# A change to a kernel

A Trainium2 kernel in Tile for eight cores. Each change is traced through the code before it is run; then its result is given, and at the end why.

## The inputs

From the reference program:

~~~python
kernel_name = 'mk_macaron_d1_jaxref_r8_2745a8'
_drawn_inputs = setup_float32
def setup_float32(seed: int=0):
    np.random.seed(seed)
    _w = jnp.asarray
    def _L0_attn_setup():
        import jax, jax.numpy as jnp
        import numpy as np
        import math
        HIDDEN = 256
        NUM_HEADS = 16
        HEAD_SIZE = HIDDEN // NUM_HEADS
        BATCH = 2
        SEQ = 256
        key = jax.random.key(0)
        k_x, k_wq, k_bq, k_wo, k_bo = jax.random.split(key, 5)
        scale_in = 1.0 / math.sqrt(HIDDEN)
        return {'x': jax.random.normal(k_x, (BATCH, SEQ, HIDDEN), dtype=jnp.float32), 'Wqkv': jax.random.normal(k_wq, (HIDDEN, 3 * HIDDEN), dtype=jnp.float32) * scale_in, 'bqkv': jax.random.normal(k_bq, (3 * HIDDEN,), dtype=jnp.float32) * 0.01, 'Wo': jax.random.normal(k_wo, (HIDDEN, HIDDEN), dtype=jnp.float32) * scale_in, 'bo': jax.random.normal(k_bo, (HIDDEN,), dtype=jnp.float32) * 0.01}
    _L0_attn_in = _L0_attn_setup()
    def _L0_ffn_setup():
        import jax, jax.numpy as jnp
        import numpy as np
        HIDDEN = 256
        N_EXPERTS = 8
        N_SHARED = 2
        TOP_K = 2
        MOE_FF = 176
        SHARED_FF = N_SHARED * MOE_FF
        SCALE = 2.5
        BATCH, SEQ = (2, 128)
        key = jax.random.key(0)
        ks = jax.random.split(key, 8)
        s = 0.02
        return {'hidden_states': jax.random.normal(ks[0], (BATCH, SEQ, HIDDEN), jnp.float32), 'gate_w': jax.random.normal(ks[1], (N_EXPERTS, HIDDEN), jnp.float32) * s, 'shared_wg': jax.random.normal(ks[2], (SHARED_FF, HIDDEN), jnp.float32) * s, 'shared_wu': jax.random.normal(ks[3], (SHARED_FF, HIDDEN), jnp.float32) * s, 'shared_wd': jax.random.normal(ks[4], (HIDDEN, SHARED_FF), jnp.float32) * s, 'exp_wg': jax.random.normal(ks[5], (N_EXPERTS, MOE_FF, HIDDEN), jnp.float32) * s, 'exp_wu': jax.random.normal(ks[6], (N_EXPERTS, MOE_FF, HIDDEN), jnp.float32) * s, 'exp_wd': jax.random.normal(ks[7], (N_EXPERTS, HIDDEN, MOE_FF), jnp.float32) * s}
    _L0_ffn_in = _L0_ffn_setup()
    _d = {'L0_attn_x': _L0_attn_in['x'], 'L0_attn_Wqkv': _L0_attn_in['Wqkv'], 'L0_attn_bqkv': _L0_attn_in['bqkv'], 'L0_attn_Wo': _L0_attn_in['Wo'], 'L0_attn_bo': _L0_attn_in['bo'], 'L0_ffn_gate_w': _L0_ffn_in['gate_w'], 'L0_ffn_shared_wg': _L0_ffn_in['shared_wg'], 'L0_ffn_shared_wu': _L0_ffn_in['shared_wu'], 'L0_ffn_shared_wd': _L0_ffn_in['shared_wd'], 'L0_ffn_exp_wg': _L0_ffn_in['exp_wg'], 'L0_ffn_exp_wu': _L0_ffn_in['exp_wu'], 'L0_ffn_exp_wd': _L0_ffn_in['exp_wd']}
    _x0 = _d['L0_attn_x']
    _d['L0_attn_x'] = jax.random.normal(jax.random.fold_in(jax.random.key(0), 1), (4, 512, 256), dtype=_x0.dtype)
    del _x0
    return _d
def setup_float32(seed=0):
    import zlib
    import numpy as np
    out = dict(_drawn_inputs(seed))
    spreads = {}
    factors = {'L0_attn_bqkv': 4.878,
     'L0_attn_bo': 5.872,
     'L0_ffn_gate_w': 8.569,
     'L0_ffn_shared_wg': 2.893,
     'L0_ffn_shared_wu': 2.862,
     'L0_ffn_shared_wd': 2.857,
     'L0_ffn_exp_wg': 2.721,
     'L0_ffn_exp_wu': 2.692,
     'L0_ffn_exp_wd': 2.679}
    for name, (base, spread) in spreads.items():
        noise = np.random.default_rng([zlib.crc32(name.encode()), seed]).standard_normal(out[name].shape)
        drawn = base * np.exp(spread * noise) if base else spread * noise
        out[name] = jnp.asarray(drawn.astype(out[name].dtype))
    for name, factor in factors.items():
        out[name] = (out[name] * factor).astype(out[name].dtype)
    return out
def setup_inputs():
    return {k: jnp.asarray(v).astype(jnp.bfloat16) for k, v in setup_float32(0).items()}
~~~

## The kernel

This version passes the check below.

~~~python
import contextlib
import numpy as np
import ml_dtypes
import concourse.bass as bass
import concourse.tile as tile
from concourse import mybir
from concourse.kernels.custom_comms.operand import DstId, remote_transfer
from concourse.libnrt import (
    PhysicalAddress,
    get_dma_mask_from_physical,
    logical_to_physical_core_id,
)
from concourse.masks import make_identity
F32 = mybir.dt.float32
BF = mybir.dt.bfloat16
ALU = mybir.AluOpType
ACT = mybir.ActivationFunctionType
AX = mybir.AxisListType
PSUM = bass.MemoryType.PSUM
LNEXP = "natural_log_exp_and_others"
NODE = 128
FF = 1408
FFT = 1760
NCH = 14
def input_shard_spec():
    return {"L0_attn_x": (("core_a", "core_b"), None, None)}
def _target(arm, rank):
    lg = arm.logical - arm.logical % 8 + rank
    ph = logical_to_physical_core_id(lg, arm.node_id_4, trn_type="TRN2")
    src = arm.pa.phys
    return PhysicalAddress.from_phys(ph), get_dma_mask_from_physical(src, ph)
def kernel(tc: tile.TileContext, ins: dict, outs: list) -> None:
    nc = tc.nc
    v, s, g, t, sy = nc.vector, nc.scalar, nc.gpsimd, nc.tensor, nc.sync
    out = outs[0]
    x_in = ins["L0_attn_x"]
    jreg = sy.partition_id() % 2
    u = np.arange(64)
    m = np.zeros((2, 128, 64), np.float32)
    for j in range(2):
        m[j, 0:64] = u[:, None] <= u[None, :]
        m[j, 64:128] = (u[:, None] <= u[None, :]) if j == 1 else (u[:, None] < u[None, :])
    mask_d = nc.inline_tensor(m.astype(ml_dtypes.bfloat16), name="maskc")
    f = np.zeros((2, 128, 2, 2, 128), np.float32)
    for j in range(2):
        for kb in range(2):
            f[j, 64 * kb : 64 * kb + 64, 0, kb] = m[j].T
        f[j, 64:128, 0, 0] = 1.0
    f[:, :, 1] = -40000.0 * (1.0 - f[:, :, 0])
    full_d = nc.inline_tensor(f, name="maskq")
    with (
        tc.tile_pool(name="const", bufs=1) as cp,
        tc.tile_pool(name="big", bufs=1) as bp,
        tc.tile_pool(name="work", bufs=3) as wk,
        tc.tile_pool(name="ps", bufs=1, space=PSUM) as ps,
    ):
        def p_tile(dt=F32):
            return ps.tile([128, 512 if dt == F32 else 1024], dt, name="ps", tag="P", bufs=7)
        def run(*gens):
            gens = list(gens)
            while gens:
                gens = [q for q in gens if next(q, gens) is not gens]
        st_ = contextlib.ExitStack()
        E = mybir.EngineType
        st_.enter_context(tc.manual_schedule(engines={E.Activation, E.PE, E.DVE, E.Pool}))
        s.preload_act_table(ACT.Silu)
        dum = cp.tile([128, 512], BF, name="dum")
        v.memset(dum[:].bitcast(F32), 0.0)
        def warm(n):
            for _ in range(n):
                t.matmul(po[:, 272:512], lhsT=dum[:, 0:128], rhs=dum[:, 0:240], start=True, stop=True)
        def warm_p(n):
            P = p_tile()
            for _ in range(n):
                t.matmul(P[:], lhsT=dum[:, 0:128], rhs=dum[:], start=True, stop=True)
        po = ps.tile([128, 512], F32, name="po", tag="O", bufs=1)
        warm(27)
        idf = cp.tile([128, 128], F32, name="idf")
        make_identity(nc, idf[:])
        idb = cp.tile([128, 128], BF, name="idb")
        v.tensor_copy(out=idb[:], in_=idf[:])
        ones = cp.tile([128, 128], BF, name="ones")
        v.memset(ones[:], 1.0)
        mhalf = cp.tile([128, 1], F32, name="mhalf")
        v.memset(mhalf[:], -0.5)
        tops = []
        for i in range(6):
            top = cp.tile([128, 8], F32, name=f"top{i}")
            v.memset(top[:], -1.0)
            tops.append(top)
        x0 = bp.tile([128, 2, 256], BF, name="x0")
        sy.dma_start(
            out=x0[:],
            in_=x_in[0].rearrange("(k p j) d -> j p k d", k=2, p=128)[bass.ds(jreg, 1)],
        )
        gw = cp.tile([8, 256], BF, name="gw")
        s.dma_start(out=gw[:], in_=ins["L0_ffn_gate_w"][:, :])
        wS, wE = {}, {}
        for nm in ("wg", "wu"):
            wS[nm] = bp.tile([128, 2, 384], BF, name=nm + "S")
            wE[nm] = bp.tile([128, 2, FF], BF, name=nm + "E")
            v.memset(wS[nm][:, :, 352:], 0.0)
        for nm in ("wg", "wu"):
            sy.dma_start_transpose(out=wS[nm][:, :, 0:352], in_=ins["L0_ffn_shared_" + nm][:, :])
        for nm in ("wg", "wu"):
            sy.dma_start_transpose(
                out=wE[nm][:], in_=ins["L0_ffn_exp_" + nm].rearrange("e f d -> (e f) d")
            )
        wdn = bp.tile([128, 8, 2, 176], BF, name="wdn")
        sy.dma_start(out=wdn[:], in_=ins["L0_ffn_exp_wd"].rearrange("e (p r) f -> p e (r f)", r=2))
        sdn = bp.tile([128, 2, 352], BF, name="sdn")
        sy.dma_start(out=sdn[:], in_=ins["L0_ffn_shared_wd"].rearrange("(p r) f -> p r f", r=2))
        wqkv = bp.tile([128, 2, 768], BF, name="wqkv")
        sy.dma_start(out=wqkv[:], in_=ins["L0_attn_Wqkv"].rearrange("(k p) f -> p k f", p=128))
        wo = bp.tile([128, 2, 256], BF, name="wo")
        sy.dma_start(out=wo[:], in_=ins["L0_attn_Wo"].rearrange("(k p) f -> p k f", p=128))
        brow = cp.tile([1, 768], BF, name="brow")
        sy.dma_start(out=brow[:], in_=ins["L0_attn_bqkv"].rearrange("(o f) -> o f", o=1))
        bo = cp.tile([1, 256], BF, name="bo")
        sy.dma_start(out=bo[:], in_=ins["L0_attn_bo"].rearrange("(o f) -> o f", o=1))
        mask = cp.tile([128, 64], BF, name="mask")
        sy.dma_start(out=mask[:], in_=mask_d[bass.ds(jreg, 1)].rearrange("o p f -> (o p) f"))
        qw = bp.tile([128, 2, 2, 16, 32], BF, name="qw")
        g.memset(qw[:].bitcast(F32), 0.0)
        Vp = bp.tile([128, 4, 16, 17], BF, name="Vp")
        v.memset(Vp[:, :, :, 16:17], 1.0)
        bpad = cp.tile([1, 2, 16, 32], BF, name="bpad")
        v.memset(bpad[:].bitcast(F32), 0.0)
        wdT = bp.tile([128, NCH, 256], BF, name="wdT")
        v.memset(wdT[96:128, 2, :].bitcast(F32), 0.0)
        pta = bp.tile([128, 2, 4, 2, 256], BF, name="pta")
        ptb = bp.tile([128, 4, 4, 512], BF, name="ptb")
        v.memset(pta[:, :, :, :, 0:64].rearrange("p a j z f -> p (a j z) f"), 0.0)
        v.memset(ptb[:, :, :, 0:64].rearrange("p a j f -> p (a j) f"), 0.0)
        gwT = cp.tile([128, 2, 8], F32, name="gwT")
        gsum = cp.tile([8, 1], F32, name="gsum")
        gwc = cp.tile([8, 256], F32, name="gwc")
        s.activation(out=gwc[:], in_=gw[:], func=ACT.Copy, scale=-1.0 / 256, accum_out=gsum[:])
        s.activation(out=gwc[:], in_=gw[:], func=ACT.Identity, bias=gsum[:], scale=1.0)
        p = p_tile()
        for k in range(2):
            t.transpose(p[:, k * 8 : k * 8 + 8], gwc[:, k * 128 : (k + 1) * 128], idf[0:8, 0:8])
        s.copy(out=gwT[:], in_=p[:, 0:16].rearrange("p (k e) -> p k e", k=2))
        def norm(x, xn, rs=None):
            st = wk.tile([128, 6], F32, name="st")
            mv = wk.tile([128, 2], F32, name="mv")
            if rs is None:
                rs = wk.tile([128, 1], F32, name="rs")
            v.bn_stats(out=st[:], in_=x)
            v.bn_aggr(out=mv[:], in_=st[:])
            v.tensor_scalar(out=rs[:], in0=mv[:, 1:2], scalar1=1e-5, scalar2=None, op0=ALU.add)
            g.tensor_tensor(out=rs[:], in0=rs[:], in1=mhalf[:], op=ALU.pow)
            yield
            v.tensor_scalar(out=xn, in0=x, scalar1=mv[:, 0:1], scalar2=rs[:], op0=ALU.subtract, op1=ALU.mult)
        def raw_logits(x, out, cp32=s.copy):
            bf = x.dtype == BF
            p = p_tile(BF if bf else F32)
            for k in range(2):
                t.transpose(p[:, k * 128 : (k + 1) * 128], x[:, k * 128 : (k + 1) * 128], (idb if bf else idf)[:])
            x32 = wk.tile([128, 2, 128], F32, name="x32")
            cp32(out=x32[:], in_=p[:, 0:256].rearrange("p (k f) -> p k f", k=2))
            yield
            p = p_tile()
            for k in range(2):
                t.matmul(p[:, 0:8], lhsT=x32[:, k, :], rhs=gwT[:, k, :], start=(k == 0), stop=(k == 1))
            out.append(p[:, 0:8])
        def norm_t(x, xT, out):
            rs = wk.tile([128, 1], F32, name="rs")
            xn = wk.tile([128, 256], BF, name="xn")
            yield from norm(x, xn[:], rs)
            p = p_tile(BF)
            for k in range(2):
                t.transpose(p[:, k * 128 : (k + 1) * 128], xn[:, k * 128 : (k + 1) * 128], idb[:])
            yield
            v.tensor_copy(out=xT, in_=p[:, 0:256].rearrange("p (k f) -> p k f", k=2))
            out.append(rs)
        def logits_silu(out):
            sl = wk.tile([128, 8], F32, name="sl")
            s.activation(out=sl[:], in_=out[0], func=ACT.Silu, scale=out[1][:])
            out.append(sl)
        def each(n, shape, dt, nm):
            return [wk.tile(shape, dt, name=f"{nm}{i}") for i in range(n)]
        def route_steps(lg, w16s):
            n = len(lg)
            r = range(n)
            sc, m8, rest = (each(n, [128, 8], F32, nm) for nm in ("sc", "m8", "rest"))
            den, w, w16 = each(n, [128, 1], F32, "den"), each(n, [128, 8], F32, "w"), each(n, [128, 8, 16], BF, "w16")
            tp = [tops.pop() for _ in r]
            yield
            for i in r:
                v.tensor_scalar(
                    out=sc[i][:], in0=lg[i][0], scalar1=lg[i][1][:], scalar2=1e-30, op0=ALU.mult, op1=ALU.add
                )
            yield
            for i in r:
                v.reciprocal(out=sc[i][:], in_=sc[i][:])
            yield
            for i in r:
                v.tensor_tensor(out=sc[i][:], in0=sc[i][:], in1=lg[i][2][:], op=ALU.mult)
            yield
            for i in r:
                v.max(out=m8[i][:], in_=sc[i][:])
            yield
            for i in r:
                v.tensor_copy(out=tp[i][:, 0:2], in_=m8[i][:, 0:2])
                v.tensor_scalar(
                    out=den[i][:], in0=m8[i][:, 0:1], scalar1=m8[i][:, 1:2], scalar2=1e-20, op0=ALU.add, op1=ALU.add
                )
            yield
            for i in r:
                v.match_replace(out=rest[i][:], in_to_replace=tp[i][:], in_values=sc[i][:], imm_value=0.0)
                v.reciprocal(out=den[i][:], in_=den[i][:])
            yield
            for i in r:
                v.tensor_tensor(out=w[i][:], in0=sc[i][:], in1=rest[i][:], op=ALU.subtract)
            yield
            for i in r:
                v.tensor_scalar(
                    out=w16[i][:],
                    in0=w[i][:].unsqueeze(2).broadcast_to((128, 8, 16)),
                    scalar1=den[i][:],
                    scalar2=1.25,
                    op0=ALU.mult,
                    op1=ALU.mult,
                )
            w16s.extend(w16)
        def route(lg):
            w16 = []
            run(route_steps(lg, w16))
            return w16
        def spread(w16, wb):
            p = p_tile(BF)
            n = len(w16)
            for i in range(n):
                t.transpose(p[:, i * 128 : (i + 1) * 128], w16[i][:].rearrange("p e i -> p (e i)"), idb[:])
            v.tensor_copy(out=wb, in_=p[:, 0 : n * 128])
        def prep_d():
            wdr = bp.tile([128, 2, FF], BF, name="wdr")
            for r in range(2):
                s.copy(out=wdr[:, r, :].rearrange("p (e f) -> p e f", e=8), in_=wdn[:, :, r, :])
            yield
            for c0 in (3, 7, 11, 0):
                cs = range(c0, {0: 3, 3: 7, 7: 11, 11: 14}[c0])
                p = p_tile(BF)
                for c in cs:
                    for r in range(2):
                        o = ((c - c0) * 2 + r) * 128
                        if c < 3:
                            n = min(128, 352 - c * 128)
                            src = sdn[:, r, c * 128 : c * 128 + n]
                        else:
                            n = 128
                            src = wdr[:, r, c - 3 : FF : 11]
                        t.transpose(p[0:n, o : o + 128], src, idb[:])
                for c in ([0, 1], [2]) if c0 == 0 else (list(cs),):
                    n = 96 if c == [2] else 128
                    src = p[0:n, (c[0] - c0) * 256 : (c[-1] + 1 - c0) * 256].rearrange(
                        "p (c r d) -> p c r d", r=2, d=128
                    )
                    dst = wdT[0:n, c[0] : c[-1] + 1, :].rearrange("p c (d r) -> p c r d", r=2)
                    if c0 == 0:
                        v.tensor_scalar(out=dst, in0=src, scalar1=0.5, scalar2=None, op0=ALU.mult)
                    else:
                        s.copy(out=dst, in_=src)
                yield
        ORDER = (*range(3, NCH), 0, 1, 2)
        def w_chunk(nm, c, k):
            if c < 3:
                return wS[nm][:, k, c * 128 : (c + 1) * 128]
            return wE[nm][:, k, c - 3 : FF : 11]
        def mm_chunks(wn, cs, xT, n):
            P = p_tile()
            for i, c in enumerate(cs):
                for k in range(2):
                    t.matmul(
                        P[:, i * n : (i + 1) * n], lhsT=w_chunk(wn, c, k), rhs=xT[:, k, :], start=(k == 0), stop=(k == 1)
                    )
            return P
        def weigh(sg, cs, wb, n, eng=v):
            i0 = sum(c < 3 for c in cs)
            if i0 < len(cs):
                eng.tensor_tensor(
                    out=sg[:, i0 : len(cs), :],
                    in0=sg[:, i0 : len(cs), :],
                    in1=wb.unsqueeze(1).broadcast_to((128, len(cs) - i0, n)),
                    op=ALU.mult,
                )
        def down(hc, x, xo, pd_=None):
            if pd_ is None:
                pd_ = p_tile()
            for i, c in enumerate(ORDER):
                t.matmul(pd_[:, 0:256], lhsT=hc(c), rhs=wdT[:, c, :], start=(i == 0), stop=(i == NCH - 1))
            yield
            v.tensor_tensor(out=xo, in0=pd_[:, 0:256], in1=x, op=ALU.add)
        def ffn(xT, wb, hs, pool=()):
            q = []
            def mats():
                for ti in range(4):
                    cs = range(4 * ti, min(4 * ti + 4, NCH))
                    n = len(cs)
                    sg, u = (wk.tile([128, 4, 128], BF, name=nm, bufs=5) for nm in ("sg", "u"))
                    P = mm_chunks("wg", cs, xT, 128)
                    s.activation(out=sg[:, 0:n, :].rearrange("p i f -> p (i f)"), in_=P[:, 0 : n * 128], func=ACT.Silu)
                    yield
                    P = mm_chunks("wu", cs, xT, 128)
                    s.copy(out=u[:, 0:n, :].rearrange("p i f -> p (i f)"), in_=P[:, 0 : n * 128])
                    q.append((cs, sg, u))
                    yield
            def prods():
                for ti in range(4):
                    cs, sg, u = q[ti]
                    n = len(cs)
                    h = wk.tile([128, 4, 128], BF, name=f"h{ti}", bufs=2)
                    v.tensor_tensor(out=h[:, 0:n, :], in0=sg[:, 0:n, :], in1=u[:, 0:n, :], op=ALU.mult)
                    hs.append(h)
                    yield
            def weighs():
                for ti in range(4):
                    weigh(hs[ti], q[ti][0], wb, 128, g if ti in pool else v)
                    yield
            return mats(), prods(), weighs()
        def steps(q, n):
            for _ in range(n):
                next(q, None)
        def ffn_all(f):
            m, h, w = f
            for _ in range(4):
                steps(m, 2)
                steps(h, 1)
                steps(w, 1)
        bcol = cp.tile([128, 8], F32, name="bcol")
        bob = cp.tile([128, 256], F32, name="bob")
        bvc = cp.tile([128, 2], BF, name="bvc")
        def prep_q():
            for qk in range(2):
                g.tensor_copy(
                    out=qw[:, :, qk, :, 0:16],
                    in_=wqkv[:, :, qk * 256 : (qk + 1) * 256].rearrange("p k (h n) -> p k h n", h=16),
                )
            g.tensor_copy(
                out=bpad[:, :, :, 0:16], in_=brow[:, 0:512].rearrange("o (q h n) -> o q h n", q=2, h=16)
            )
        def prep_b():
            pb = p_tile()
            bpv = bpad[:].rearrange("o q h n -> o (q h n)")
            for c in range(8):
                t.matmul(
                    pb[:, c : c + 1], lhsT=bpv[:, c * 128 : (c + 1) * 128], rhs=ones[0:1, 0:1], start=True, stop=True
                )
            for c in range(2):
                t.matmul(
                    pb[:, 8 + c : 9 + c],
                    lhsT=brow[:, 512 + c * 128 : 512 + (c + 1) * 128],
                    rhs=ones[0:1, 0:1],
                    start=True,
                    stop=True,
                )
            s.copy(out=bcol[:], in_=pb[:, 0:8])
            s.copy(out=bvc[:], in_=pb[:, 8:10])
        def prep_o():
            pb3 = p_tile()
            for c in range(2):
                t.matmul(
                    pb3[:, 0:256],
                    lhsT=bvc[:, c : c + 1].broadcast_to((128, 128)),
                    rhs=wo[:, c, :],
                    start=(c == 0),
                    stop=False,
                )
            t.matmul(pb3[:, 0:256], lhsT=ones[0:1, :], rhs=bo[:], start=False, stop=True)
            s.copy(out=bob[:], in_=pb3[:, 0:256])
        x1 = [bp.tile([128, 256], F32, name=f"x1{b}") for b in range(2)]
        x2 = [bp.tile([128, 256], F32, name=f"x2{b}") for b in range(2)]
        xT2 = [bp.tile([128, 2, 128], BF, name=f"xTb{b}") for b in range(2)]
        xTp = [bp.tile([128, 2, 128], BF, name=f"xTp{b}") for b in range(2)]
        def norm2(b):
            xn = wk.tile([128, 256], BF, name="xnb")
            yield from norm(x1[b][:], xn[:])
            yield
            p = p_tile(BF)
            for k in range(2):
                t.transpose(p[:, k * 128 : (k + 1) * 128], xn[:, k * 128 : (k + 1) * 128], idb[:])
            v.tensor_copy(out=xT2[b][:], in_=p[:, 0:256].rearrange("p (k f) -> p k f", k=2))
        def send2(b, cc):
            for arm in tc.SwitchCoreId([mybir.EngineType.Pool], n=4 * NODE):
                pa, mk = _target(arm, (arm.logical % 8) ^ 1)
                assert mk == 0xFFFF, mk
                cc.remote_dma(
                    xTp[b][:], xT2[b][:], remote_sem=cc.sems[b], pid=pa.pnc, routing_id=pa.rid, dma_engine_mask=mk
                )
            cc.wait_inc(cc.sems[b], 16, acquire=[xTp[b][:]])
        qT = [bp.tile([128, 4, 128], BF, name=f"qT{b}") for b in range(2)]
        kT = [bp.tile([128, 4, 2, 2, 64], BF, name=f"kT{b}") for b in range(2)]
        oT = [bp.tile([128, 2, 128], BF, name=f"oT{b}") for b in range(2)]
        def proj(b, peer):
            qwv = qw[:].rearrange("p k q h n -> p k q (h n)")
            src = (xTp if peer else xT2)[b]
            for qk in (1,) if peer else (0, 1):
                P = p_tile()
                for c in range(4):
                    for k in range(2):
                        t.matmul(
                            P[:, c * 128 : (c + 1) * 128],
                            lhsT=qwv[:, k, qk, c * 128 : (c + 1) * 128],
                            rhs=src[:, k, :],
                            start=(k == 0),
                            stop=(k == 1),
                        )
                pin = P[:].rearrange("p (c f) -> p c f", c=4)
                bias = bcol[:, 4 * qk : 4 * qk + 4].unsqueeze(2).broadcast_to((128, 4, 128))
                if qk:
                    for c in range(0, 4, 2):
                        v.tensor_tensor(
                            out=kT[b][:, c : c + 2, :, peer, :],
                            in0=pin.rearrange("p c (k f) -> p c k f", k=2)[:, c : c + 2],
                            in1=bias.rearrange("p c (k f) -> p c k f", k=2)[:, c : c + 2],
                            op=ALU.add,
                        )
                        if c == 0:
                            yield
                elif b == 0:
                    for c in range(4):
                        s.activation(
                            out=qT[b][:, c, :], in_=pin[:, c, :], func=ACT.Identity, bias=bcol[:, c : c + 1], scale=1.0
                        )
                else:
                    v.tensor_tensor(out=qT[b][:], in0=pin, in1=bias, op=ALU.add)
                yield
            P = p_tile()
            o = 64 * peer
            for kb in range(2):
                for k in range(2):
                    t.matmul(
                        P[o : o + 64, kb * 256 : (kb + 1) * 256],
                        lhsT=src[:, k, kb * 64 : (kb + 1) * 64],
                        rhs=wqkv[:, k, 512:768],
                        start=(k == 0),
                        stop=(k == 1),
                    )
            v.tensor_copy(
                out=Vp[o : o + 64, 2 * b : 2 * b + 2, :, 0:16],
                in_=P[o : o + 64, :].rearrange("p (k h n) -> p k h n", k=2, h=16),
            )
            yield
        def blk(b, kb):
            return 128 * (2 * b + 1 - kb)
        def smm(dst, b, c, j, kb):
            sl = slice(32 * j, 32 * j + 32)
            q0 = 64 if kb == 2 * b + 1 else 0
            t.matmul(
                dst,
                lhsT=kT[kb // 2][sl, c, kb % 2].rearrange("p o f -> p (o f)"),
                rhs=qT[b][sl, c, q0:128],
                start=True,
                stop=True,
            )
        def causal(pts):
            for pt in pts:
                n = pt.shape[1]
                dg = pt[:, :, 64:192].rearrange("p z (k f) -> p z k f", k=2)
                v.tensor_tensor(
                    out=dg, in0=dg, in1=mask[:].unsqueeze(1).unsqueeze(1).broadcast_to((128, n, 2, 64)), op=ALU.mult
                )
        def att(b, i):
            nz = 2 - b
            w = 256 + 256 * b
            Ps = [p_tile() for _ in range(4)]
            for z in range(nz):
                for kb in range(2 * b + 2):
                    for j in range(4):
                        o = z * w + blk(b, kb) + (64 if kb == 2 * b + 1 else 0)
                        n = 64 if kb == 2 * b + 1 else 128
                        smm(Ps[j][:, o : o + n], b, nz * i + z, j, kb)
            pts = [ptb[:, i, j].unsqueeze(1) if b else pta[:, i, j] for j in range(4)]
            for j in range(4):
                s.activation(
                    out=pts[j][:, :, 64:w],
                    in_=Ps[j][:].rearrange("p (z f) -> p z f", z=nz)[:, :, 64:w],
                    func=ACT.Exp,
                    scale=0.25,
                )
                yield
            out_[b, i] = pts
        out_ = {}
        def att_all(b, i):
            run(att(b, i))
            return out_[b, i]
        def pv0(c, pts):
            pv(0, c, lambda j, kb: pts[j][:, c % 2, blk(0, kb) : blk(0, kb) + 128])
        def pv1(c, pts):
            pv(1, c, lambda j, kb: pts[j][:, 0, blk(1, kb) : blk(1, kb) + 128])
        def pv(b, c, p_of):
            nk = 2 * b + 2
            for j in range(4):
                h = 4 * c + j
                for kb in range(nk):
                    t.matmul(
                        po[:, h * 17 : h * 17 + 17],
                        lhsT=p_of(j, kb),
                        rhs=Vp[:, kb, h, :],
                        start=(kb == 0),
                        stop=(kb == nk - 1),
                        skip_group_check=True,
                    )
        def scale_o(b):
            o3 = po[:, 0:272].rearrange("p (h n) -> p h n", n=17)
            v.reciprocal(out=recs[:, b, :], in_=o3[:, :, 16])
            ob = wk.tile([128, 16, 16], BF, name="ob", bufs=2)
            v.tensor_tensor(
                out=ob[:], in0=o3[:, :, 0:16], in1=recs[:, b, :].unsqueeze(2).broadcast_to((128, 16, 16)), op=ALU.mult
            )
            yield
            p = p_tile(BF)
            for k in range(2):
                t.transpose(
                    p[:, k * 128 : (k + 1) * 128], ob[:].rearrange("p h n -> p (h n)")[:, k * 128 : (k + 1) * 128], idb[:]
                )
            v.tensor_copy(out=oT[b][:], in_=p[:, 0:256].rearrange("p (k f) -> p k f", k=2))
        def in_range():
            cl = wk.tile([128, 32], F32, name="cl", bufs=1)
            r = recs[:].rearrange("p b h -> p (b h)")
            g.tensor_scalar(out=cl[:], in0=r, scalar1=1e-30, scalar2=1e30, op0=ALU.max, op1=ALU.min)
            g.tensor_tensor(out=cl[:], in0=cl[:], in1=r, op=ALU.subtract)
            g.tensor_scalar(out=cl[:], in0=cl[:], scalar1=1e38, scalar2=None, op0=ALU.mult)
            g.tensor_tensor(out=oks[:], in0=cl[:], in1=cl[:], op=ALU.mult)
        def count():
            p = p_tile()
            t.matmul(p[0:1, 0:32], lhsT=ones[:, 0:1], rhs=oks[:], start=True, stop=True)
            s.activation(out=okc[:], in_=p[0:1, 0:32], func=ACT.Copy, accum_out=flag)
        def attend_max(b, fm):
            nk = 2 * b + 2
            w = nk * 128
            for c in range(4):
                pts = []
                for j in range(4):
                    sl = slice(32 * j, 32 * j + 32)
                    P = p_tile()
                    for kb in range(nk):
                        t.matmul(
                            P[:, kb * 128 : (kb + 1) * 128],
                            lhsT=qT[b][sl, c, :],
                            rhs=kT[kb // 2][sl, c, kb % 2].rearrange("p o f -> p (o f)"),
                            start=True,
                            stop=True,
                        )
                    sc = wk.tile([128, 512], F32, name="scm", bufs=2)
                    s.copy(out=sc[:, 0:w], in_=P[:, 0:w])
                    dg = sc[:, w - 256 : w]
                    v.tensor_tensor(out=dg, in0=dg, in1=fm[:, 0, :], op=ALU.mult)
                    v.tensor_tensor(out=dg, in0=dg, in1=fm[:, 1, :], op=ALU.add)
                    mx = wk.tile([128, 1], F32, name="mx", bufs=2)
                    v.reduce_max(out=mx[:], in_=sc[:, 0:w], axis=AX.X)
                    v.tensor_scalar(out=mx[:], in0=mx[:], scalar1=-0.25, scalar2=None, op0=ALU.mult)
                    pm = wk.tile([128, 512], BF, name="pm", bufs=2)
                    s.activation(out=pm[:, 0:w], in_=sc[:, 0:w], func=ACT.Exp, scale=0.25, bias=mx[:])
                    T = p_tile(BF)
                    for kb in range(nk):
                        t.transpose(T[:, kb * 128 : (kb + 1) * 128], pm[:, kb * 128 : (kb + 1) * 128], idb[:])
                    pt = wk.tile([128, 512], BF, name=f"pt{j}", bufs=2)
                    v.tensor_copy(out=pt[:, 0:w], in_=T[:, 0:w])
                    pts.append(pt)
                pv(b, c, lambda j, kb: pts[j][:, kb * 128 : (kb + 1) * 128])
            run(scale_o(b))
        recs = bp.tile([128, 2, 16], F32, name="recs")
        oks = bp.tile([128, 32], BF, name="oks")
        okc = cp.tile([1, 32], F32, name="okc")
        def out_proj(b):
            pw = p_tile()
            for c in range(2):
                t.matmul(pw[:, 0:256], lhsT=oT[b][:, c, :], rhs=wo[:, c, :], start=(c == 0), stop=(c == 1))
            v.tensor_tensor(out=x2[b][:], in0=pw[:, 0:256], in1=x1[b][:], op=ALU.add)
        ev0 = bp.tile([128, 8, 256], BF, name="ev0")
        ev1 = bp.tile([128, 8, 256], BF, name="ev1")
        ev2 = bp.tile([128, 8, 258], BF, name="ev2")
        flag = ev2[0:1, 0, 256:258].bitcast(F32)
        v.memset(ev2[:, :, 256:258].bitcast(F32), 0.0)
        def gather(bufs, sems, cc):
            for arm in tc.SwitchCoreId([mybir.EngineType.Pool], n=4 * NODE):
                pa, mk = _target(arm, 0)
                r = arm.logical % 8
                if r == 0:
                    cc.wait_entry_barrier(synchronizes=[ev[:, 1:, :] for ev in bufs])
                for ev, sem in zip(bufs, sems):
                    if r:
                        cc.remote_dma(
                            ev[:, r, :],
                            ev[:, 0, :],
                            remote_sem=sem,
                            pid=pa.pnc,
                            routing_id=pa.rid,
                            dma_engine_mask=mk,
                        )
                    else:
                        tot = 0
                        for q in range(1, 8):
                            ph = logical_to_physical_core_id(arm.logical + q, arm.node_id_4, trn_type="TRN2")
                            tot += bin(get_dma_mask_from_physical(ph, arm.pa.phys)).count("1")
                        cc.wait_inc(sem, tot, acquire=[ev[:, 1:, :]])
        def store(b, src):
            if src.shape[2] == 256:
                ov = out.rearrange("b (k p j) d -> k p b (j d)", k=2, p=128)[b]
                ei = src.rearrange("p (b j) d -> p b (j d)", j=2)
                for i in range(2):
                    sy.dma_start(out=ov[:, 2 * i : 2 * i + 2], in_=ei[:, 2 * i : 2 * i + 2])
            else:
                ov = out.rearrange("b (k p j) d -> k p b j d", k=2, p=128)[b]
                ei = src[:, :, 0:256].rearrange("p (b j) d -> p b j d", j=2)
                for i in range(4):
                    sy.dma_start(out=ov[:, i], in_=ei[:, i])
        st2 = contextlib.ExitStack()
        xT1 = bp.tile([128, 2, 256], BF, name="xT1")
        wb1 = bp.tile([128, 256], BF, name="wb1")
        sg1 = bp.tile([128, NCH, 256], BF, name="sg1")
        hs1 = bp.tile([128, NCH, 256], BF, name="hs1")
        lg1 = [[], []]
        l1 = [norm_t(x0[:, b, :], xT1[:, :, b * 128 : (b + 1) * 128], lg1[b]) for b in range(2)]
        r1 = [raw_logits(x0[:, b, :], lg1[b]) for b in range(2)]
        for b in range(2):
            next(l1[b])
            next(r1[b])
        run(*r1)
        for b in range(2):
            next(l1[b])
        warm(4)
        run(*l1)
        for b in range(2):
            logits_silu(lg1[b])
        warm(6)
        def pair(i):
            return range(2 * i, 2 * i + 2)
        def two(a, i):
            return a[:, 2 * i : 2 * i + 2, :]
        def gate1(i):
            P = mm_chunks("wg", pair(i), xT1, 256)
            s.activation(out=two(sg1, i).rearrange("p i f -> p (i f)"), in_=P[:], func=ACT.Silu)
        def up1(i):
            P = mm_chunks("wu", pair(i), xT1, 256)
            v.tensor_tensor(
                out=two(hs1, i).rearrange("p i f -> p (i f)"),
                in0=P[:],
                in1=two(sg1, i).rearrange("p i f -> p (i f)"),
                op=ALU.mult,
            )
        gate1(0)
        w16 = route(lg1)
        up1(0)
        for i in range(1, 6):
            gate1(i)
        spread(w16, wb1[:])
        gate1(6)
        for i in range(1, 7):
            weigh(two(sg1, i), pair(i), wb1[:], 256, v if i < 4 else g)
        pd = prep_d()
        for i in range(1, 7):
            up1(i)
            if i == 3:
                next(pd)
        prep_q()
        run(pd)
        s.preload_act_table(ACT.Exp)
        cc = st2.enter_context(
            tc.collective(replica_groups=[list(range(8))], shared_outs=[xTp[0][:], xTp[1][:]], sems=3)
        )
        passed = cc.remote_sem_update_broadcast(cc.sems[2]).ins
        n2 = [norm2(b) for b in range(2)]
        dn = [down(lambda c, o=o: hs1[:, c, o : o + 128], x0[:, b, :], x1[b][:]) for b, o in ((0, 0), (1, 128))]
        next(dn[0])
        run(dn[0])
        next(n2[0])
        prep_b()
        next(dn[1])
        next(n2[0])
        run(dn[1])
        run(n2[0])
        prep_o()
        send2(0, cc)
        next(n2[1])
        pj = proj(0, 0)
        next(pj)
        next(n2[1])
        next(pj)
        pk = proj(0, 1)
        next(pk)
        run(n2[1])
        send2(1, cc)
        cc.wait_inc(cc.sems[2], passed.remote_sem_inc(), acquire=[xTp[1][:]])
        st2.close()
        p0 = att_all(0, 0)
        next(pj)
        next(pk)
        p1 = att_all(0, 1)
        pj1 = proj(1, 0)
        steps(pj1, 3)
        pk1 = proj(1, 1)
        steps(pk1, 2)
        run(pj)
        run(pk)
        causal(p0)
        q0 = att_all(1, 0)
        run(pj1)
        run(pk1)
        q1 = att_all(1, 1)
        for b in range(2):
            g.tensor_tensor(out=x1[b][:], in0=x1[b][:], in1=bob[:], op=ALU.add)
        warm(2)
        pv0(0, p0)
        pv0(1, p0)
        causal(p1)
        q2 = att_all(1, 2)
        warm(2)
        pv0(2, p1)
        pv0(3, p1)
        so = [scale_o(b) for b in range(2)]
        next(so[0])
        causal(q0)
        q3 = att_all(1, 3)
        s.preload_act_table(ACT.Silu)
        warm_p(2)
        run(so[0])
        causal(q1)
        warm_p(1)
        out_proj(0)
        xT3 = [bp.tile([128, 2, 128], BF, name=f"xT3{b}") for b in range(2)]
        wb3 = [bp.tile([128, 128], BF, name=f"wb3{b}") for b in range(2)]
        lg3 = [[], []]
        l3 = [norm_t(x2[b][:], xT3[b][:], lg3[b]) for b in range(2)]
        r3 = [raw_logits(x2[b][:], lg3[b]) for b in range(2)]
        next(l3[0])
        next(r3[0])
        pv1(0, q0)
        causal(q2)
        pv1(1, q1)
        warm(2)
        pv1(2, q2)
        causal(q3)
        run(r3[0])
        next(l3[0])
        next(l3[0], None)
        pv1(3, q3)
        hs = [[], []]
        m, h, w = [
            list(z) for z in zip(*(ffn(xT3[b], wb3[b][:], hs[b], ((1, 2), (1,))[b]) for b in range(2)))
        ]
        logits_silu(lg3[0])
        steps(m[0], 1)
        next(so[1])
        run(so[1])
        steps(m[0], 1)
        out_proj(1)
        next(l3[1])
        in_range()
        steps(m[0], 1)
        next(r3[1])
        w16 = []
        rt = route_steps(lg3[:1], w16)
        steps(m[0], 1)
        steps(rt, 5)
        run(r3[1])
        steps(m[0], 2)
        steps(h[0], 1)
        steps(rt, 2)
        next(l3[1])
        run(rt)
        steps(m[0], 1)
        run(l3[1])
        logits_silu(lg3[1])
        spread(w16, wb3[0][:])
        steps(m[0], 1)
        steps(w[0], 1)
        steps(h[0], 1)
        steps(w[0], 1)
        w16 = []
        rt = route_steps(lg3[1:], w16)
        steps(rt, 3)
        steps(h[0], 1)
        steps(w[0], 1)
        steps(m[1], 2)
        steps(rt, 3)
        steps(h[0], 1)
        run(rt)
        steps(w[0], 1)
        steps(m[1], 4)
        steps(h[1], 1)
        spread(w16, wb3[1][:])
        steps(w[1], 1)
        steps(h[1], 1)
        steps(w[1], 1)
        def down3(b, y, p=None):
            return down(lambda c: hs[b][c // 4][:, c % 4, :], x2[b][:], y, p)
        y0, y1 = ev0[:, 0, :], ev1[:, 0, :]
        y0r = ev2[:, 0, 0:256]
        dn = down3(0, y0, po[:, 0:256])
        next(dn)
        count()
        steps(m[1], 2)
        steps(h[1], 1)
        steps(w[1], 1)
        run(dn)
        cc = st2.enter_context(
            tc.collective(replica_groups=[list(range(8))], shared_outs=[e[:, 1:, :] for e in (ev0, ev1, ev2)], sems=3)
        )
        gather([ev0], cc.sems[0:1], cc)
        with tc.If(sy.partition_id() == 0):
            store(0, ev0[:])
        steps(h[1], 1)
        steps(w[1], 1)
        v.tensor_copy(out=y0r, in_=y0)
        run(down3(1, y1))
        nbad = nc.values_load(
            ev2[0:1, 0, 256:258].bitcast(mybir.dt.int32), skip_runtime_bounds_check_because="only compared with 0"
        )
        with tc.If(nbad != 0, preferred_fallthrough_block=False):
            fm = bp.tile([128, 2, 256], F32, name="fm")
            sy.dma_start(out=fm[:], in_=full_d[bass.ds(jreg, 1)].rearrange("o p z k f -> (o p) z (k f)"))
            s.preload_act_table(ACT.Exp)
            for b in range(2):
                attend_max(b, fm)
                out_proj(b)
            s.preload_act_table(ACT.Silu)
            for b in range(2):
                lg = []
                run(raw_logits(x2[b][:], lg))
                run(norm_t(x2[b][:], xT3[b][:], lg))
                logits_silu(lg)
                spread(route([lg]), wb3[b][:])
            for b in range(2):
                hs[b].clear()
                ffn_all(ffn(xT3[b], wb3[b][:], hs[b]))
                run(down3(b, (y0r, y1)[b]))
        gather([ev1, ev2], cc.sems[1:3], cc)
        fs = cp.tile([1, 8], F32, name="fs")
        fv = ev2[0:1, :, 256:258].bitcast(F32).rearrange("o r f -> o (r f)")
        g.tensor_tensor(out=fs[:, 0:4], in0=fv[:, 0:4], in1=fv[:, 4:8], op=ALU.add)
        g.tensor_tensor(out=fs[:, 4:6], in0=fs[:, 0:2], in1=fs[:, 2:4], op=ALU.add)
        g.tensor_tensor(out=fs[:, 6:7], in0=fs[:, 4:5], in1=fs[:, 5:6], op=ALU.add)
        st_.close()
        with tc.If(sy.partition_id() == 0):
            store(1, ev1[:])
            redo = nc.values_load(
                fs[0:1, 6:7].bitcast(mybir.dt.int32),
                engines=(E.SP,),
                skip_runtime_bounds_check_because="only compared with 0",
            )
            with tc.If(redo != 0, preferred_fallthrough_block=False):
                store(0, ev2[:])
        st2.close()
~~~

## The check

Each version is built for the chip and then run in the instruction-level simulator with its race detector on. The run must end, and the outputs must be finite and agree with the reference within bounds. A version can fail by a data race, a semaphore race, a deadlock, NaN or inf, wrong values, a read of memory that it has not written, or a refusal by the build. The simulator fills memory that was never written with NaN and refuses most reads of bytes that still belong to an earlier tile. Tile gives a tile its slot at its first write; tiles of one tag take their slots in the order in which the code first writes them, while other ready work may be reordered; a deadlock over slots is found when the kernel is built.

## Change 1, to the kernel above

~~~diff
--- before.py
+++ after.py
@@ -237,7 +237,7 @@
         def prep_d():
             wdr = bp.tile([128, 2, FF], BF, name="wdr")
             for r in range(2):
-                s.copy(out=wdr[:, r, :].rearrange("p (e f) -> p e f", e=8), in_=wdn[:, :, r, :])
+                v.tensor_copy(out=wdr[:, r, :].rearrange("p (e f) -> p e f", e=8), in_=wdn[:, :, r, :])
             yield
             for c0 in (3, 7, 11, 0):
                 cs = range(c0, {0: 3, 3: 7, 7: 11, 11: 14}[c0])
@@ -259,7 +259,7 @@
                     )
                     dst = wdT[0:n, c[0] : c[-1] + 1, :].rearrange("p c (d r) -> p c r d", r=2)
                     if c0 == 0:
-                        v.tensor_scalar(out=dst, in0=src, scalar1=0.5, scalar2=None, op0=ALU.mult)
+                        s.mul(dst, src, 0.5)
                     else:
                         s.copy(out=dst, in_=src)
                 yield
@@ -644,16 +644,14 @@
         gate1(0)
         w16 = route(lg1)
         up1(0)
-        for i in range(1, 6):
+        spread(w16, wb1[:])
+        for i in range(1, 7):
             gate1(i)
-        spread(w16, wb1[:])
-        gate1(6)
-        for i in range(1, 7):
             weigh(two(sg1, i), pair(i), wb1[:], 256, v if i < 4 else g)
         pd = prep_d()
         for i in range(1, 7):
             up1(i)
-            if i == 3:
+            if i > 1:
                 next(pd)
         prep_q()
         run(pd)
~~~

### Trace

1. The hunks, in order.
 - `prep_d` head: the two `wdr[:, r, :]` copies from `wdn` move from ScalarE to VectorE, SBUF to SBUF, views [128, 8, 176].
 - `prep_d` tail, `c0 == 0` only: PSUM tile `p` (tag "P") times 0.5 into `wdT` chunks 0 to 2 moves from VectorE to `s.mul(dst, src, 0.5)`.
 - Main body: `spread` moves from after `gate1(5)` to directly after `up1(0)`. The `weigh` loop merges into the `gate1` loop for i = 1..6. This touches tag "P" order, `wb1` and `sg1`.
 - `next(pd)` runs for i = 2..6 instead of only i = 3.

2. Does the VectorE copy have legal operands? `wdr` is [128, 2, 1408], so one r gives 1408 = 8*176 as [128, 8, 176]; `wdn[:, :, r, :]` has the same shape. Both are bf16 in SBUF at partition 0. `wdn` is filled whole by `sy.dma_start(out=wdn[:], ...)` before any `prep_d` step. The readers are the transposes of `wdr[:, r, c - 3 : FF : 11]`, 128 columns each (1408/11); Tile orders PE after the new writer through the tile's access history. Closed.

3. Is `s.mul` legal with these views? For `[0, 1]`, `src` is `p[0:128, 0:512]` as [128, 2, 2, 128] and `dst` is `wdT[0:128, 0:2, :]` as [128, 2, 2, 128]. For `[2]`, n = 96, `src` is `p[0:96, 512:768]` and `dst` is `wdT[0:96, 2:3, :]`. The Trainium skill's PSUM page lets ScalarE read any dtype at element alignment, and the output is in SBUF, so the 4-byte write rule does not apply. The ScalarE page lists multiplying by a constant among its operations. A factor of 0.5 in bf16 gives the value the VectorE form gave. Rows 96..127 of chunk 2 still come from `v.memset(wdT[96:128, 2, :]...)`, disjoint from the new write.

4. Could the activation table be wrong for it? The set in use is Silu's, and `s.preload_act_table(ACT.Exp)` comes after `run(pd)`. The skill says cheap functions such as copy and identity sit in every set, and the neighbouring `s.copy` already needs only that. No fault here.

5. Does `pd` run out under `next(pd)`, which has no default? The generator yields once after the `wdr` copies and once after each of c0 = 3, 7, 11, 0: five yields. i = 2, 3, 4, 5, 6 makes five calls. i = 2 writes `wdr`; i = 3 transposes chunks 3..6; i = 4 chunks 7..10; i = 5 chunks 11..13; i = 6 chunks 0..2. The sixth resume is in `run(pd)`, where `next(q, gens)` returns the default. No StopIteration, and all 14 chunks are written before `down`.

6. Is `wb1` written before every weigh, and is each product taken after its weigh? `w16 = route(lg1)` precedes `up1(0)`, then `spread(w16, wb1[:])` transposes two tiles and writes `p[:, 0:256]` to all 256 columns. Then trip i = 1: Silu writes `sg1` chunks 2, 3; `weigh` has i0 = 1, so only chunk 3 is scaled. i = 3 scales chunks 6, 7 on VectorE; i = 4 and i = 6 use GpSimd, all operands SBUF. `up1(1)` starts only after the loop and reads scaled `sg1`. Chunks 0, 1 in `up1(0)` are shared and unscaled, as the function intends. Values stay.

7. Can the in-order queues and seven "P" slots form a cycle? Up to `up1(0)` nothing moved. The logits tiles are last read in `route_steps`' first scaling and in `logits_silu`, both earlier in program order. From `spread` on, each "P" tile gets its reader issued in the same call: copy, Silu, product, or `prep_d` evacuation. At most one is pending in code order, so any older holder waits only for earlier work.

8. Does any new cross-engine wait point backwards? VectorE at i = 2 holds the `wdr` copies, which wait for the `wdn` DMA alone; that DMA follows the weight transposes on SP and waits for no compute. VectorE's weigh(1) waits on Silu(1), which waits on PE `gate1(1)`, whose slot needs earlier readers only. `up1(4)` waits on GpSimd weigh(4), which waits on Silu(4) and `wb1`. PE transposes at i = 3 wait on the VectorE copies at i = 2. Every arrow goes to an earlier line. Closed.

9. Could PSUM banks collide? Each `p_tile` is 2 KiB, one bank (512 fp32 or 1024 bf16). The `c0 == 0` tile has both readers on ScalarE now, after the PE transposes; Tile inserts those waits. No new allocation appears, so space is unchanged.

10. Weighing: no fault was found. The riskiest new access is the ScalarE scaling of the PSUM tile into `wdT`, closed by matching shapes and the plain constant multiply; the bare `next(pd)` is closed by five yields against five calls. The forecast is a pass.

Verdict before the run: it passes the check (chance of passing: 95 in 100).

### Result

The version passed the check.

## Why change 1 passed

A near version was refused by the build:

~~~text
AssertionError: matmul: the stationary operand (lhsT) lowers to [[2816, 128], [352, 8], [11, 16]], which must be a [K, M] pattern with exactly one free dimension (got 3 dims including the partition dim); slice or rearrange lhsT so its free dims merge (the compiler back end: "RHS AP can only have one free dimension")
~~~

From that version to this one:

~~~diff
--- before.py
+++ after.py
@@ -236,4 +236,8 @@
             v.tensor_copy(out=wb, in_=p[:, 0 : n * 128])
         def prep_d():
+            wdr = bp.tile([128, 2, FF], BF, name="wdr")
+            for r in range(2):
+                v.tensor_copy(out=wdr[:, r, :].rearrange("p (e f) -> p e f", e=8), in_=wdn[:, :, r, :])
+            yield
             for c0 in (3, 7, 11, 0):
                 cs = range(c0, {0: 3, 3: 7, 7: 11, 11: 14}[c0])
@@ -247,5 +251,5 @@
                         else:
                             n = 128
-                            src = wdn[:, :, r, c - 3 : 176 : 11]
+                            src = wdr[:, r, c - 3 : FF : 11]
                         t.transpose(p[0:n, o : o + 128], src, idb[:])
                 for c in ([0, 1], [2]) if c0 == 0 else (list(cs),):
@@ -256,5 +260,5 @@
                     dst = wdT[0:n, c[0] : c[-1] + 1, :].rearrange("p c (d r) -> p c r d", r=2)
                     if c0 == 0:
-                        v.tensor_scalar(out=dst, in0=src, scalar1=0.5, scalar2=None, op0=ALU.mult)
+                        s.mul(dst, src, 0.5)
                     else:
                         s.copy(out=dst, in_=src)
@@ -648,5 +652,5 @@
         for i in range(1, 7):
             up1(i)
-            if i > 2:
+            if i > 1:
                 next(pd)
         prep_q()
~~~

The place most easily broken is the operand of the `prep_d` transposes. `t.transpose(p[0:n, o : o + 128], src, idb[:])` puts `src` in the stationary position, and by the near version's message that operand must be a [K, M] pattern with exactly one free dimension.

The near version sliced `wdn[:, :, r, c - 3 : 176 : 11]` directly. `wdn` is [128, 8, 2, 176], so the row step is 2816, the expert step is 2*176 = 352, and the slice gives 16 elements at step 11: the printed `[[2816, 128], [352, 8], [11, 16]]`. The two free dims could merge only if the expert step were 16*11 = 176; the `r` axis makes it 352.

This version keeps `wdr`, where each r holds the 8*176 = 1408 values contiguously, so `wdr[:, r, c - 3 : FF : 11]` is one free dim of 128 elements at step 11. Moving that copy from `s.copy` to `v.tensor_copy` changes the engine, not the layout.

The yield after the `wdr` copies, which the near version lacks and the kernel above already has, also matters for the count: five yields, and `if i > 1` makes five calls of `next(pd)` (i = 2..6), so no bare `next` meets an exhausted generator. The early `spread` is safe because `route(lg1)` has filled `w16` by then, and `wb1` is written before the first `weigh`.

The trace in hindsight. The forecast was right. Step 2 came nearest to the deciding point: it counted 128 columns (1408/11) in `wdr[:, r, c - 3 : FF : 11]`, but did not name the one-free-dimension limit on a stationary operand, which only the near version's message states. Steps 5 and 6 closed the generator count and the `wb1` order.

Step 7 is false in two clauses. That each "P" tile from `spread` on gets its reader in the same call fails in `down`, which fills `pd_` and yields before its `tensor_tensor`, so after `next(dn[1])` its tile is pending while `next(n2[0])` follows. "At most one is pending in code order" fails in `att`, which fills the four tiles of `Ps = [p_tile() for _ in range(4)]` before the first Exp reads one. Within the changed loops, each tile's reader does come in the same call.

The result settles the doubts about `s.mul` from PSUM and about slot cycles for the build and simulator; a chip run is not run.

To carry over. When a change reroutes or restages data that feeds a transpose, write out the stationary operand's steps and counts and check that its free dims merge into one; where a generator is stepped with a bare `next`, count its yields against the calls.
